# A change to a kernel

A Trainium2 kernel in raw Bass. Each change is traced through the code before it is run; then its result is given, and at the end why.

## The inputs

The reference program's inputs, by name, type and shape:

~~~text
L0_attn_hidden_states: float32 [16, 256, 128]
L0_attn_Wq: float32 [128, 128]
L0_attn_bq: float32 [128]
L0_attn_Wk: float32 [128, 128]
L0_attn_bk: float32 [128]
L0_attn_Wv: float32 [128, 128]
L0_attn_bv: float32 [128]
L0_attn_W1: float32 [128, 128]
L0_attn_b1: float32 [128]
L0_attn_W2: float32 [128, 16]
L0_attn_b2: float32 [16]
L0_ffn_router_w: float32 [32, 128]
L0_ffn_router_bias: float32 [32]
L0_ffn_gate_w: float32 [32, 128, 128]
L0_ffn_up_w: float32 [32, 128, 128]
L0_ffn_down_w: float32 [32, 128, 128]
L0_ffn_sgate_w: float32 [512, 128]
L0_ffn_sup_w: float32 [512, 128]
L0_ffn_sdown_w: float32 [128, 512]
L1_attn_ln1_g: float32 [128]
L1_attn_ln1_b: float32 [128]
L1_attn_ln2_g: float32 [128]
L1_attn_ln2_b: float32 [128]
L1_attn_time_decay: float32 [128]
L1_attn_time_first: float32 [128]
L1_attn_time_mix_k: float32 [128]
L1_attn_time_mix_v: float32 [128]
L1_attn_time_mix_r: float32 [128]
L1_attn_att_Wk: float32 [128, 128]
L1_attn_att_Wv: float32 [128, 128]
L1_attn_att_Wr: float32 [128, 128]
L1_attn_att_Wo: float32 [128, 128]
L1_attn_cm_k: float32 [128]
L1_attn_cm_r: float32 [128]
L1_attn_ffn_Wk: float32 [512, 128]
L1_attn_ffn_Wr: float32 [128, 128]
L1_attn_ffn_Wv: float32 [128, 512]
L1_ffn_shared_w1: float32 [512, 128]
L1_ffn_shared_w2: float32 [128, 512]
L1_ffn_experts_w1: float32 [8, 512, 128]
L1_ffn_experts_w2: float32 [8, 128, 512]
L1_ffn_gate_w: float32 [8, 128]
~~~

## The kernel

This version passes the check below. Parts that the changes do not touch are left out, as marked.

~~~python
import itertools
from contextlib import ExitStack
import numpy as np
import concourse.bass as bass
from concourse import mybir
F32 = mybir.dt.float32
F32R = mybir.dt.float32r
BF16 = mybir.dt.bfloat16
I32 = mybir.dt.int32
ALU = mybir.AluOpType
ACT = mybir.ActivationFunctionType
AX = mybir.AxisListType
P = 128
NB, T = 16, 256
TILES = NB * T // P
GROUPS = 8
TPG = TILES // GROUPS
GW = TPG * P
BPG = GW // T
TPB = T // P
N = TILES * P
HEADS, HD = 16, 8
HR = 32
LO, HI = 16, 16
VC = 2 * HD + 2
# ... lines 26 to 31 left out
CH_RWKV = 4
# ... lines 33 to 38 left out
FROM = 1
# ... lines 40 to 64 left out
class Chain:
    def __init__(self, eng, sem, base=0):
        self.eng, self.sem, self.base, self.n = eng, sem, base, 0
    def mark(self, ins):
        self.n += 1
        ins.then_inc(self.sem, 1)
    def wait(self):
        self.eng.wait_ge(self.sem, FROM + self.base + self.n)
    def link(self, ins):
        self.mark(ins)
        self.wait()
def build(nc, a, out):
    top = ExitStack()
    with top:
        def keep(name, cols, dt=F32, rows=P):
            return top.enter_context(nc.sbuf_tensor(name, [rows, cols], dt))
        ready, taken, spent = [], [], []
        def ready_semaphores(n):
            engines = (nc.sync, nc.scalar, nc.vector, nc.gpsimd, nc.tensor)
            for i in range(n):
                ready.append(nc.alloc_semaphore(f"ready_{next(serial)}"))
                engines[i % len(engines)].sem_inc(ready[-1], FROM)
# ... lines 87 to 90 left out
        def plain_semaphore(name):
            return nc.alloc_semaphore(f"{name}_{next(serial)}")
# ... lines 93 to 96 left out
        def renew_semaphores(pool):
            for x in spent:
                pool.sem_clear(x)
            for x in spent:
                pool.sem_inc(x, FROM)
# ... lines 102 to 105 left out
        h_tok = keep("h_tok", N)
        ident = keep("ident", P)
# ... lines 108 to 113 left out
        g_stats, g_mv = keep("g_stats", TPG * 6), keep("g_mv", TPG * 2)
# ... lines 115 to 131 left out
        def merge_steps(c, st, mean_, var_, tmp_, count):
# ... lines 133 to 136 left out
            c.wait()
# ... lines 138 to 141 left out
            c.wait()
            c.mark(nc.vector.tensor_scalar(tmp_, tmp_, count / 2, None, ALU.mult))
            yield
            c.wait()
            c.mark(nc.vector.tensor_tensor(var_, var_, tmp_, ALU.add))
            yield
            c.wait()
        def inverse_root_steps(c, y, v, tmp):
            c.mark(nc.vector.tensor_scalar(y.bitcast(I32), v.bitcast(I32), -0.5, ROOT_SEED, ALU.mult, ALU.add))
            yield
            for _ in range(ROOT_STEPS):
                c.wait()
                c.mark(nc.vector.tensor_tensor(tmp, y, y, ALU.mult))
                yield
                c.wait()
                c.mark(nc.vector.scalar_tensor_tensor(tmp, tmp, -0.5, v, ALU.mult, ALU.mult))
                yield
                c.wait()
                c.mark(nc.vector.scalar_tensor_tensor(y, tmp, 1.5, y, ALU.add, ALU.mult))
                yield
            c.wait()
# ... lines 163 to 169 left out
        def group_root_steps(c, st, mv, rstd_, var_, tmp):
# ... lines 171 to 173 left out
            c.wait()
# ... lines 175 to 177 left out
            c.wait()
            yield from inverse_root_steps(c, rstd_[:, :], var_[:, :], tmp)
        def group_stats(c, src, st):
            for t in range(TPG):
                c.mark(nc.vector.bn_stats(st[:, t * 6:t * 6 + 6], src[:, t * P:(t + 1) * P]))
        def group_root(c, src, st, mv, rstd_, var_):
            group_stats(c, src, st)
            c.wait()
            for _ in group_root_steps(c, st, mv, rstd_, var_, root_tmp[:, 0:TPG]):
                pass
        def transposes(pe, src, banks, ready, done, evacuated, which):
            for g in which:
                pe.wait_ge(ready, FROM + g + 1)
# ... lines 191 to 196 left out
        with ExitStack() as s:
            x_loaded = [semaphore("x_loaded") for _ in range(XPARTS)]
            made = semaphore("constants_made")
            with nc.Block() as block:
# ... lines 201 to 212 left out
                def _(pool):
                    nc.gpsimd.memset(ident[:, :], 0.0).then_inc(made, 1)
# ... lines 215 to 219 left out
        with ExitStack() as c_weights:
            c_in = {n: c_weights.enter_context(nc.sbuf_tensor("c_" + n, [P, a[n].shape[1]], F32)) for n in RWKV_IN}
# ... lines 222 to 226 left out
def attention0(nc, a, env):
    x_tok, y_tok, h_tok = env["x_tok"], env["y_tok"], env["h_tok"]
    ident, ones = env["ident"], env["ones"]
    phase = ExitStack()
    with phase:
# ... lines 232 to 243 left out
        with ExitStack() as s:
            def tb(name, cols, dt=F32, rows=P):
                return s.enter_context(nc.sbuf_tensor(name, [rows, cols], dt))
# ... lines 247 to 277 left out
            with nc.Block() as block:
                @block.sync
                def _(sp):
# ... lines 281 to 284 left out
                    for i, n in enumerate("qk"):
                        sp.dma_start(w_qk[:, i * P:(i + 1) * P], a["W" + n]).then_inc(weights, 16)
# ... lines 287 to 359 left out
                def _(act):
                    for rows, first in ((slice(0, HR), 0), (slice(HR, PR), HR), (slice(PR, P), 0)):
                        nc.scalar.activation(pick[rows, :].rearrange("p (h t) -> p h t", t=P),
                                             ident[rows, first:first + HEADS].unsqueeze(2).broadcast_to(
                                                 [rows.stop - rows.start, HEADS, P]), ACT.Copy).then_inc(pick_made, 1)
                    nc.scalar.activation(q_parts[PR:P, :].rearrange("p (t c) -> p t c", c=P),
                                         env["zeros"][PR:P, :].unsqueeze(1).broadcast_to([P - PR, TILES, P]),
                                         ACT.Copy).then_inc(rows_cleared, 1)
                    with act.Fori(0, GROUPS // 2) as g2:
                        for u in range(2):
                            act.wait_ge(fm_ps, FROM + g2 * 2 + u + 1)
                            nc.scalar.activation(at(h_fm, g2 * (2 * GW) + u * GW, GW), ps[6 + u][:, :],
                                                 ACT.Copy).then_inc(fm_sb, 1)
                    for n in range(2 * NTURN):
                        half, x, hq = n // NTURN, n % NTURN // (NTURN // 2), n % (NTURN // 2)
                        act.wait_ge(turned_ps, FROM + n + 1)
                        dst = rows_fm["qk"[x]][:, :].rearrange("p (b h t) -> p h b t", h=HEADS, t=HI)
                        nc.scalar.activation(
                            dst[:, hq * TPG:(hq + 1) * TPG, half * NB // 2:(half + 1) * NB // 2, :],
                            ps[2 + n % 2][:, :].rearrange("p (h b t) -> p h b t", h=TPG, t=HI),
                            ACT.Copy).then_inc(turned_sb, 1)
                    act.wait_ge(weights, FROM + WLOADS * 16)
                    for g in range(GROUPS):
# ... lines 383 to 393 left out
                        nc.scalar.activation(v_tok[:, g * GW:(g + 1) * GW], ps[7][:, :], ACT.Copy).then_inc(vt_sb, 1)
                @block.vector
                def _(dve):
# ... lines 397 to 405 left out
                    def row_roots(half):
# ... lines 407 to 412 left out
                        c.wait()
# ... lines 414 to 452 left out
                    def centre(g):
# ... lines 454 to 457 left out
                        c.wait()
# ... lines 459 to 467 left out
                        c.wait()
                        dve.sem_inc(centred, 1)
# ... lines 470 to 487 left out
        with ExitStack() as s:
            def tb(name, cols, dt=F32, rows=P):
                return s.enter_context(nc.sbuf_tensor(name, [rows, cols], dt))
# ... lines 491 to 499 left out
            rest = tb("rest", HEADS * VC)
# ... lines 501 to 523 left out
            with nc.Block() as block:
                @block.vector
                def _(dve):
# ... lines 527 to 542 left out
                    def constant_parts():
# ... lines 544 to 549 left out
                        c.wait()
# ... lines 551 to 590 left out
                    def step(b_, parity):
                        now, before = not is_at(b_, NB), not is_at(b_, 0)
# ... lines 593 to 605 left out
                def _(act):
                    act.sem_inc(qk_sb, AHEAD)
                    with act.Fori(0, NB // AHEAD) as b4_:
                        for u in range(AHEAD):
# ... lines 610 to 613 left out
                            nc.scalar.activation(hi_r[u][HR:PR, :], qn[u][HR:PR, :], ACT.Copy).then_inc(high_out, 1)
# ... lines 615 to 622 left out
                    nc.scalar.activation(k_sum[:, :], pso[1][:, 0:NB * HEADS], ACT.Copy, scale=0.5).then_inc(ksum_sb, 1)
                    with act.Fori(0, NB // 2) as b2_:
                        for u in range(2):
                            nc.scalar.activation(k_neg[u][:, :], at(k_tok, b2_ * (2 * TPB * HEADS) + u * TPB * HEADS,
                                                                    TPB * HEADS),
                                                 ACT.Copy, scale=-1.0).then_inc(neg_ready, 1)
                            for j in range(TPB):
# ... lines 630 to 641 left out
                                nc.scalar.activation(part[:, :, 0, :], cols[:, :].rearrange(
                                    "p (h r) -> p h r", r=VC), ACT.Copy).then_inc(hi_ready, 1)
# ... lines 644 to 648 left out
                                nc.scalar.activation(part[:, :, 1, :], rest[:, :].rearrange(
                                    "p (h r) -> p h r", r=VC), ACT.Copy).then_inc(mid_ready, 1)
                                signs(1).then_inc(masks_act, 1)
                @block.gpsimd
                def _(pool):
# ... lines 654 to 656 left out
                    pool.sem_inc(parted, AHEAD)
# ... lines 658 to 694 left out
                    def step(b_, parity):
                        now, before = not is_at(b_, NB), not is_at(b_, 0)
# ... lines 697 to 711 left out
                def _(pe):
                    pe.sem_inc(qk_ps, AHEAD)
# ... lines 714 to 770 left out
                    def step(b_, parity):
                        now, before = not is_at(b_, NB), not is_at(b_, 0)
# ... lines 773 to 788 left out
def routed(nc, a, env, layer):
    x_tok, y_tok, h_tok, ident = (env[n] for n in ("x_tok", "y_tok", "h_tok", "ident"))
    stats, mean, rstd, spread = (env[n] for n in ("stats", "mean", "rstd", "spread"))
    gated = layer == 0
    E, K, SH, WE = ((E0, K0, SH0, WE0), (E1, K1, CH1, WE1))[layer]
    pre = f"e{layer}_"
    LW = E + 8
    NP, PT, GPP = 2, TILES // 2, GROUPS // 2
    PE_COLS = PT * E
# ... lines 798 to 802 left out
    XB, YB, GB, LAG = 4, 4, 4 if gated else 5, 9 if gated else 6
# ... lines 804 to 817 left out
    with ExitStack() as s:
        def tb(name, cols, dt=F32, rows=P):
            return s.enter_context(nc.sbuf_tensor(pre + name, [rows, cols], dt))
        def bank(name, n=1):
# ... lines 822 to 871 left out
        G = gates[:, :].rearrange("p (t e) -> p t e", e=E)
# ... lines 873 to 893 left out
        loaded = [sem(f"loaded{i}") for i in range(XB)]
# ... lines 895 to 910 left out
        def tile(x, t):
            return x[:, t * P:(t + 1) * P]
        def group(x, g):
            return x[:, g * GW:(g + 1) * GW]
        with nc.Block() as block:
            @block.sync
            def _(sp):
# ... lines 918 to 951 left out
                if not gated:
                    for g in range(GROUPS):
                        sp.wait_ge(x_ready, FROM + g + 1)
                        sp.dma_start(env["out"][g * BPG:(g + 1) * BPG].rearrange("b (u p) c -> p b u c", p=P),
                                     group(x_tok, g).rearrange("p (b u c) -> p b u c", u=TPB, c=P)).then_inc(
# ... lines 957 to 963 left out
            def _(pool):
# ... lines 965 to 984 left out
                for part in range(NP):
                    pool.wait_ge(placed, FROM + part + 1)
                    for t in range(part * PT, (part + 1) * PT):
                        for k in range(K):
                            nc.gpsimd.indirect_dma_start(
                                out=xs[part], out_offset=bass.IndirectOffsetOnAxis(ap=rows_of[:, t * K + k:t * K + k + 1], axis=0),
                                in_=tile(h_tok, t), in_offset=None, bounds_check=ROWS - 1).then_inc(scattered[t // TPG], 16)
# ... lines 992 to 1006 left out
            def _(pe):
# ... lines 1008 to 1035 left out
                def owners(part):
                    pe.wait_ge(owner_ready, FROM + part + 1)
                    nc.tensor.matmul(ps_l[0:1, 0:P], owner[:, :], ident[:, :], start=True, stop=True).then_inc(owner_ps, 1)
# ... lines 1039 to 1109 left out
                def turn_x(q):
                    pe.wait_ge(loaded[q % XB], FROM + 16 * (q // XB + 1))
# ... lines 1112 to 1210 left out
            def _(act):
# ... lines 1212 to 1224 left out
                def turned(g):
                    act.wait_ge(fm_ps, FROM + g + 1)
                    nc.scalar.activation(h_fm[g][:, :], ps_t[:, :], ACT.Copy).then_inc(fm_sb, 1)
                def high(g):
                    act.wait_ge(fm_sb, FROM + g + 1)
                    nc.scalar.activation(h_hi[g][:, :], h_fm[g][:, :], ACT.Copy).then_inc(hi_sb, 1)
                def exps(part):
                    act.wait_ge(shifted, FROM + part + 1)
                    dst = G[:, part * PT:(part + 1) * PT]
                    nc.scalar.activation(dst, dst, ACT.Exp).then_inc(exped, 1)
# ... lines 1235 to 1290 left out
                def x_out(q):
                    act.wait_ge(x_ps, FROM + q + 1)
                    act.wait_ge(first_ps, FROM + max(q - 1, 0) * (1 if gated else TPG))
                    nc.scalar.activation((x_turned if gated else x_hi)[q % 2][:, :], bank_x(q)[:, :],
                                         ACT.Copy).then_inc(x_sb, 1)
# ... lines 1296 to 1305 left out
                def h_out(n):
                    act.wait_ge(h_ps, FROM + n + 1)
                    act.wait_ge(y_ps, FROM + max(n - TB + 1, 0))
                    nc.scalar.activation(h_turned[n % TB][:, :], bank_h(n)[:, :],
                                         ACT.Copy).then_inc(h_sb, 1)
                def y_out(q):
# ... lines 1312 to 1314 left out
                    nc.scalar.activation(y_rows[q % YB][:, :], bank_y(q)[:, :], ACT.Copy).then_inc(y_sb, 1)
# ... lines 1316 to 1337 left out
            def _(dve):
                c = Chain(dve, dve_own)
                cs, cr = Chain(dve, stats_own), Chain(dve, root_own)
                def add_x(g):
                    dve.wait_ge(y_normed, FROM + g + 1 - ADDED)
                    nc.vector.tensor_tensor(group(x_tok, g), group(x_tok, g), group(y_tok, g), ALU.add).then_inc(x_added, 1)
# ... lines 1344 to 1348 left out
                def x_scales(pair):
                    t0, t1 = 2 * pair * TPG, 2 * (pair + 1) * TPG
                    own_var, own_tmp = rstd[:, t0:t1], spread[:, t0:t1]
                    cs.wait()
# ... lines 1353 to 1355 left out
                    cr.wait()
# ... lines 1357 to 1375 left out
                def logits_in(part):
                    dve.wait_ge(logit_ps, FROM + (part + 1) * GPP)
                    src = ps_l[:, 0:PE_COLS].rearrange("p (t e) -> p t e", e=E)
# ... lines 1379 to 1385 left out
                def choose(part):
# ... lines 1387 to 1394 left out
                    c.wait()
# ... lines 1396 to 1402 left out
                    c.wait()
                    c.link(nc.vector.tensor_tensor(M, L[:, :, 0:E], R[:, :, 0:E], ALU.not_equal))
                    dve.sem_inc(mask_ready, 1)
                def shares(part):
                    g = G[:, part * PT:(part + 1) * PT]
                    dve.wait_ge(exped, FROM + part + 1)
                    c.link(nc.vector.tensor_tensor(g, g, M, ALU.mult))
                    c.link(nc.vector.tensor_reduce(total[:, :], g, axis=AX.X, op=ALU.add))
                    c.link(nc.vector.tensor_scalar(total[:, :], total[:, :], 1e-12, None, ALU.max))
                    c.link(nc.vector.reciprocal(total[:, :], total[:, :]))
                    c.link(nc.vector.tensor_tensor(g, g, total[:, :].unsqueeze(2).broadcast_to([P, PT, E]), ALU.mult))
                def bases(part):
# ... lines 1415 to 1424 left out
                    dve.sem_inc(summed, 1)
                def place(part):
# ... lines 1427 to 1434 left out
                    c.wait()
                    c.link(nc.vector.tensor_scalar(rows_of[:, t0 * K:t1 * K].rearrange("p (t k) -> p t k", k=K),
                                                   P8[:, t0:t1, 0:K], -1.0, None, ALU.add))
                    dve.sem_inc(placed, 1)
                    c.link(nc.vector.tensor_reduce(owner[:, :], below[:, :], axis=AX.X, op=ALU.add))
                    c.link(nc.vector.tensor_scalar(owner[:, :], owner[:, :], float(E - 1), float(WE), ALU.min, ALU.mult))
                    dve.sem_inc(owner_ready, 1)
                def table(part):
# ... lines 1443 to 1447 left out
                    dve.sem_inc(table_read, 1)
# ... lines 1449 to 1463 left out
                def shared_out(g):
                    dve.wait_ge(sum_ps, FROM + (g + 1) * SH)
                    nc.vector.tensor_copy(group(y_tok, g), ps_sum[g % len(ps_sum)][:, :]).then_inc(sum_out, 1)
# ... lines 1467 to 1472 left out
                dve.sem_inc(y_scaled, 1)
# ... lines 1474 to 1556 left out
                cn, residuals = Chain(dve, normed), []
                def residual(g):
                    y = group(y_tok, g)
                    dve.wait_ge(combined, FROM + (g + 1) * TPG)
                    g_stats, g_mv, g_rstd = env["g_stats"], env["g_mv"], env["g_rstd"]
                    env["group_stats"](cn, y, g_stats)
                    yield
                    cn.wait()
# ... lines 1565 to 1571 left out
                    cn.wait()
                    nc.vector.tensor_tensor(group(x_tok, g), group(x_tok, g), y, ALU.add).then_inc(x_ready, 1)
# ... lines 1574 to 1628 left out
def rwkv(nc, a, env):
    x_tok, y_tok, h_tok, ident = env["x_tok"], env["y_tok"], env["h_tok"], env["ident"]
    stats, mean, spread, root_tmp = (env[n] for n in ("stats", "mean", "spread", "root_tmp"))
    g_stats, g_mv, g_rstd, g_var = (env[n] for n in ("g_stats", "g_mv", "g_rstd", "g_var"))
    W1T = T + 1
    KINDS = 4
    names = ("k", "v", "r")
    with ExitStack() as s:
        def tb(name, cols, dt=F32, rows=P):
            return s.enter_context(nc.sbuf_tensor("c_" + name, [rows, cols], dt))
# ... lines 1639 to 1642 left out
        def b3(x, n=T):
            return x.rearrange("p (b t) -> p b t", t=n)
        sem = lambda n: env["semaphore"]("c_" + n)
        vec = env["c_in"]
        mats = {**vec, **{n: tb(n, CH_RWKV * P) for n in ("ffn_Wk", "ffn_Wv")}}
        rest_of = {n: tb(n + "_rest", 1) for n in ("time_mix_k", "time_mix_v", "time_mix_r", "cm_k", "cm_r")}
        now_W, was_W = ({n: tb(f"{x}_W{n}", P) for n in names} for x in ("now", "was"))
        decay, w_row = tb("decay", 1), tb("w_row", T)
        roots, root_of = tb("roots", 2 * TILES), tb("root_of", 2 * TILES)
        rstd, scale1 = roots[:, 0:TILES], roots[:, TILES:2 * TILES]
# ... lines 1653 to 1660 stand in the diff
        ex = pair("ex", KINDS * GW)
        wkv = pair("wkv", GW)
        a_st, b_st, num, den = tb("a_st", BPG * W1T), tb("b_st", BPG * W1T), tb("num", GW), tb("den", GW)
        kk = [tb(f"kk{i}", GW) for i in range(CH_RWKV)]
        gate, prod = tb("gate", GW), tb("prod", GW)
        ps_t = [bank(f"t{i}") for i in range(2)]
        ps_kvr = [bank(f"kvr{i}") for i in range(2)]
        ps_f = [bank(f"f{i}") for i in range(2)]
        ps_o, ps_v = bank("o"), bank("v")
        GPP, PT, GB = GROUPS // 2, TILES // 2, 2 * TPG
        rows_of0, weight0 = env["rows_of0"], env["weight0"]
        got = [tb(f"got{i}", K0 * P) for i in range(GB)]
        t_stats = tb("t_stats", TPG * 6)
        t_mv, t_rstd, t_var, t_shift = tb("t_mv", TPG * 2), tb("t_rstd", TPG), tb("t_var", TPG), tb("t_shift", TPG)
        t_tmp = tb("t_tmp", TPG)
# ... lines 1676 to 1682 stand in the diff
        gaps_made, widened, exped, wkv_ready, o_ps, o_sb = map(
            sem, ("gaps_made", "widened", "exped", "wkv_ready", "o_ps", "o_sb"))
        scaled2, rows2, fm2_ps, xc_ready, f_mixed = map(
            sem, ("scaled2", "rows2", "fm2_ps", "xc_ready", "f_mixed"))
        f_ps, f_sb, squared, v_ps, prod_ready, y_out, stats_done = map(
            sem, ("f_ps", "f_sb", "squared", "v_ps", "prod_ready", "y_out", "stats_done"))
# ... lines 1689 to 1693 left out
        FJ = CH_RWKV + 1
        def group(x, g):
            return x[:, g * GW:(g + 1) * GW]
        def tile(x, g, t):
            return x[:, (g * TPG + t) * P:(g * TPG + t + 1) * P]
        def col(x, g, t):
            return x[:, g * TPG + t:g * TPG + t + 1]
        with nc.Block() as block:
            @block.sync
            def _(sp):
                for n in ("ffn_Wk", "ffn_Wv"):
                    sp.dma_start(mats[n][:, :], a[n]).then_inc(loaded, 16)
                sp.wait_ge(loaded, FROM + 32)
            @block.vector
            def _(dve):
                c0 = Chain(dve, chain0)
                for x in (xa, xc):
                    for u in range(2):
                        c0.mark(nc.vector.memset(b3(x[u][:, :], W1T)[:, :, 0:1], 0.0))
                nc.vector.memset(b3(peak[:, :], W1T)[:, :, 0:1], NEVER)
                nc.vector.memset(b3(a_st[:, :], W1T)[:, :, 0:1], 0.0)
                nc.vector.memset(b3(b_st[:, :], W1T)[:, :, 0:1], 0.0)
                c0.mark(nc.vector.memset(w_row[:, :], 0.0))
                def row_scales(t0, t1):
                    cols = slice(t0, t1)
                    var = spread[:, cols]
                    env["merge_stats"](c0, stats[:, t0 * 6:t1 * 6], mean[:, cols], var, root_tmp[:, 0:t1 - t0], P // 2)
# ... lines 1721 to 1723 left out
                    c0.mark(nc.vector.tensor_scalar(of[:, 0], var, 1.0 / P, LN_EPS, ALU.mult, ALU.add))
                    c0.link(nc.vector.tensor_scalar(of[:, 1], var, (1.0 + LN_EPS) / P, LN_EPS * LN_EPS, ALU.mult, ALU.add))
                    yield
                    yield from env["inverse_root_steps"](c0, y, of, tmp)
                    c0.mark(nc.vector.scalar_tensor_tensor(shift0[:, cols], mean[:, cols], -1.0, rstd[:, cols], ALU.mult,
                                                           ALU.mult))
                    c0.link(nc.vector.scalar_tensor_tensor(shift1[:, cols], mean[:, cols], -1.0, scale1[:, cols], ALU.mult,
                                                           ALU.mult))
                    dve.sem_inc(scaled1, 1)
                for _ in row_scales(0, TILES // 2):
                    pass
                for n in rest_of:
                    c0.mark(nc.vector.tensor_scalar(rest_of[n][:, :], vec[n][:, :], -1.0, 1.0, ALU.mult, ALU.add))
                c0.wait()
                dve.sem_inc(rests_made, 1)
                for n in names:
                    W = mats["att_W" + n][:, :]
                    c0.mark(nc.vector.tensor_scalar(now_W[n][:, :], W, vec["time_mix_" + n][:, :], None, ALU.mult))
# ... lines 1742 to 1761 stand in the diff
                    was = b3(peak[:, :], W1T)[:, :, 0:T]
                    dve.wait_ge(kvr_sb, FROM + 3 * g + 1)
                    dve.wait_ge(gaps_made, FROM + g)
                    for i in range(BPG):
                        cp.mark(nc.vector.tensor_tensor_scan(peak[:, i * W1T + 1:(i + 1) * W1T], w_row[:, :],
                                                             k[:, i * T:(i + 1) * T], NEVER, ALU.add, ALU.max))
                    cp.wait()
                    dve.wait_ge(widened, FROM + g)
                    nc.vector.scalar_tensor_tensor(b3(gaps[:, :]), k3, vec["time_first"][:, :], was, ALU.add,
                                                   ALU.subtract).then_inc(gaps_made, 1)
                def output_sums(g):
# ... lines 1773 to 1775 left out
                    for i in range(BPG):
                        cols = slice(i * T, (i + 1) * T)
                        co.mark(nc.vector.tensor_tensor_scan(b_st[:, i * W1T + 1:(i + 1) * W1T], carry[:, cols],
# ... lines 1779 to 1781 left out
                    co.wait()
                    co.mark(nc.vector.tensor_tensor(b3(den[:, :]), b3(keep_), b3(b_st[:, :], W1T)[:, :, 0:T], ALU.mult))
# ... lines 1784 to 1786 left out
                    co.wait()
                    co.mark(nc.vector.tensor_tensor(den[:, :], den[:, :], put, ALU.add))
                    yield
                    for i in range(BPG):
                        cols = slice(i * T, (i + 1) * T)
                        co.mark(nc.vector.tensor_tensor_scan(a_st[:, i * W1T + 1:(i + 1) * W1T], carry[:, cols],
                                                             add[:, cols], 0.0, ALU.mult, ALU.add))
                        yield
                    co.wait()
                    co.mark(nc.vector.tensor_tensor(b3(num[:, :]), b3(keep_), b3(a_st[:, :], W1T)[:, :, 0:T], ALU.mult))
# ... lines 1797 to 1799 left out
                    co.wait()
                    co.mark(nc.vector.tensor_tensor(num[:, :], num[:, :], put, ALU.add))
                    yield
                def output_ratio(g):
                    co.mark(nc.vector.reciprocal(den[:, :], den[:, :]))
                    co.wait()
                    co.link(nc.vector.scalar_tensor_tensor(num[:, :], kvr["r"][g % 2][:, :], 1.0, num[:, :], ALU.add, ALU.mult))
# ... lines 1807 to 1815 stand in the diff
                    yield
                    cn.wait()
                    yield from env["group_root_steps"](cn, g_stats, g_mv, g_rstd, g_var, mid_tmp[:, :])
                    nc.vector.scalar_tensor_tensor(shift2[:, :], g_mv[:, :].rearrange("p (t s) -> p t s", s=2)[:, :, 0], -1.0,
                                                   g_rstd[:, :], ALU.mult, ALU.mult).then_inc(scaled2, 1)
                def product(g):
                    dve.wait_ge(v_ps, FROM + g + 1)
                    dve.wait_ge(f_sb, FROM + FJ * (g + 1))
                    dve.wait_ge(y_out, FROM + g)
                    nc.vector.scalar_tensor_tensor(prod[:, :], gate[:, :], 1.0, ps_v[:, :], ALU.add,
# ... lines 1826 to 1831 stand in the diff
                    dve.wait_ge(y_out, FROM + g + 1)
                    for t in range(TPG):
                        o = (g * TPG + t) * 6
                        nc.vector.bn_stats(stats[:, o:o + 6], tile(y_tok, g, t)).then_inc(stats_done, 1)
                        yield
                ct = Chain(dve, tail_own)
                def gathered_in(j):
# ... lines 1839 to 1850 left out
                    ct.wait()
                    dve.sem_inc(combined, TPG)
                    env["group_stats"](ct, group(y_tok, g), t_stats)
                def tail_root(j):
                    ct.wait()
# ... lines 1856 to 1858 left out
                def tail_added(j):
                    g = GPP + j
                    dve.wait_ge(t_normed, FROM + j + 1)
                    ct.mark(nc.vector.tensor_tensor(group(x_tok, g), group(x_tok, g), group(y_tok, g), ALU.add))
                    yield
                    ct.wait()
# ... lines 1865 to 1868 left out
                    ct.wait()
                ce, cs = Chain(dve, front_own), Chain(dve, front_stats)
                def front_root(st, mean_, var, tmp_, shift_, done, cols):
# ... lines 1872 to 1874 left out
                    ce.wait()
                    yield from env["inverse_root_steps"](ce, var, tmp_, root_tmp[:, cols])
                    nc.vector.scalar_tensor_tensor(shift_, mean_, -1.0, var, ALU.mult, ALU.mult).then_inc(done, 1)
                def front_y():
                    dve.wait_ge(stats_done, FROM + PT)
                    yield from front_root(stats[:, 0:PT * 6], mean[:, 0:PT], scale_y1[:, 0:PT], spread[:, 0:PT],
                                          shift_y1[:, 0:PT], front_scaled, slice(0, PT))
                def front_x(half):
                    t0, t1 = half * PT // 2, (half + 1) * PT // 2
                    cs.wait()
                    yield from front_root(stats[:, t0 * 6:t1 * 6], mean[:, t0:t1], x_rstd[:, t0:t1], spread[:, t0:t1],
                                          shift_x1[:, t0:t1], front_ready, slice(t0, t1))
                def front_added(*which):
                    for g in which:
                        dve.wait_ge(front_normed, FROM + g + 1)
                        nc.vector.tensor_tensor(group(x_tok, g), group(x_tok, g), group(y_tok, g),
# ... lines 1891 to 1903 left out
                for n in range(GROUPS + 3):
                    now = 0 <= n - 1 < GROUPS
                    together(output_sums(n - 1) if now else iter(()), tail_root(n - 1) if 0 <= n - 1 < GPP else iter(()),
                             front_y() if n == GROUPS - 1 else iter(()))
                    if n >= 3:
# ... lines 1909 to 1916 stand in the diff
                        peaks(n)
                    together(attended(n - 1) if now else iter(()), second_stream(n),
                             front_x(0) if n == GROUPS + 1 else iter(()), front_added(2, 3) if n == GROUPS + 1 else iter(()))
                    if n == GROUPS + 1:
                        together(front_x(1))
# ... lines 1922 to 1926 left out
            def _(act):
                nc.scalar.activation(decay[:, :], vec["time_decay"][:, :], ACT.Exp).then_inc(derived, 1)
                def rows_in(g):
                    act.wait_ge(scaled1, FROM + (1 if g < GPP else (g - GPP) // 2 + 2))
                    for t in range(TPG):
                        last = nc.scalar.activation(tile(y_tok, g, t), tile(x_tok, g, t), ACT.Identity,
                                                    bias=col(shift1, g, t), scale=col(scale1, g, t))
                    last.then_inc(rows1, 1)
                    for t in range(TPG):
# ... lines 1936 to 1948 stand in the diff
                    nc.scalar.activation(b3(xa[g % 2][:, :], W1T)[:, :, 1:W1T], b3(ps_t[0][:, :]), ACT.Identity,
                                         bias=vec["ln1_b"][:, :], scale=vec["ln1_g"][:, :]).then_inc(xa_ready, 1)
                def kvr_in(g):
                    act.wait_ge(wkv_ready, FROM + max(g - 1, 0))
                    for i, n in enumerate(names):
                        act.wait_ge(kvr_ps, FROM + 3 * g + i + 1)
                        nc.scalar.activation(kvr[n][g % 2][:, :], ps_kvr[(3 * g + i) % 2][:, :],
                                             ACT.Tanh if n == "r" else ACT.Copy,
                                             scale=0.5 if n == "r" else 1.0).then_inc(kvr_sb, 1)
                def feed(g):
                    act.wait_ge(v_ps, FROM + g)
                    for i in range(FJ):
                        j = FJ * g + i
                        act.wait_ge(f_ps, FROM + j + 1)
                        if i < CH_RWKV:
                            nc.scalar.activation(kk[i][:, :], ps_f[j % 2][:, :], ACT.Relu).then_inc(f_sb, 1)
                        else:
                            act.wait_ge(prod_ready, FROM + g)
                            nc.scalar.activation(gate[:, :], ps_f[j % 2][:, :], ACT.Tanh, scale=0.5).then_inc(f_sb, 1)
# ... lines 1968 to 1970 left out
                def exps(g):
                    act.wait_ge(gaps_made, FROM + g + 1)
                    e = ex[g % 2]
                    nc.scalar.activation(e[:, 0:GW], gaps[:, :], ACT.Relu, bias=turn_back[:, :])
                    nc.scalar.activation(e[:, GW:2 * GW], gaps[:, :], ACT.Relu, scale=-1.0)
                    nc.scalar.activation(e[:, 2 * GW:3 * GW], gaps[:, :], ACT.Relu, bias=turn_at[:, :], scale=-1.0)
# ... lines 1977 to 1983 stand in the diff
                                                    bias=shift2[:, t:t + 1], scale=g_rstd[:, t:t + 1])
# ... lines 1985 to 1991 stand in the diff
                    act.wait_ge(front_scaled, FROM + 1)
                    for t in range(TPG):
                        last = nc.scalar.activation(tile(y_tok, g, t), tile(y_tok, g, t), ACT.Identity,
                                                    bias=col(shift_y1, g, t), scale=col(scale_y1, g, t))
                    last.then_inc(front_normed, 1)
                def front_norm_x(g):
                    act.wait_ge(front_ready, FROM + g // 2 + 1)
                    for t in range(TPG):
                        last = nc.scalar.activation(tile(h_tok, g, t), tile(x_tok, g, t), ACT.Identity,
                                                    bias=col(shift_x1, g, t), scale=col(x_rstd, g, t))
                    last.then_inc(front_rows, 1)
                def tail_normed(j):
                    g = GPP + j
                    act.wait_ge(t_scaled, FROM + j + 1)
                    for t in range(TPG):
                        last = nc.scalar.activation(tile(y_tok, g, t), tile(y_tok, g, t), ACT.Identity,
                                                    bias=t_shift[:, t:t + 1], scale=t_rstd[:, t:t + 1])
# ... lines 2009 to 2012 left out
                for n in range(GROUPS + 2):
                    if n < GROUPS:
                        kvr_in(n)
                    if n + 1 < GROUPS:
                        rows_in(n + 1)
                    if 0 <= n - 1 < GPP:
                        tail_normed(n - 1)
                    if n + 1 < GROUPS:
# ... lines 2021 to 2032 stand in the diff
                    if n == GROUPS:
                        front_norm_y(GPP - 1)
                for g in range(2):
                    front_norm_x(g)
                act.wait_ge(front_rows, FROM + 2)
# ... lines 2038 to 2049 left out
            def _(pe):
                def turn(src, g, ready, bank_, read, done):
                    pe.wait_ge(ready, FROM + g + 1)
                    pe.wait_ge(read, FROM + g)
                    for t in range(TPG):
                        last = nc.tensor.transpose(bank_[:, t * P:(t + 1) * P], tile(src, g, t), ident[:, :])
                    last.then_inc(done, 1)
                def key_value_gate(g):
                    now, was = (b3(xa[g % 2][:, :], W1T)[:, :, i:i + T] for i in (1, 0))
                    pe.wait_ge(xa_ready, FROM + g + 1)
                    for i, n in enumerate(names):
                        j = 3 * g + i
                        pe.wait_ge(kvr_sb, FROM + max(j - 1, 0))
                        nc.tensor.matmul(ps_kvr[j % 2][:, :], now_W[n][:, :], now, start=True, stop=False)
                        nc.tensor.matmul(ps_kvr[j % 2][:, :], was_W[n][:, :], was, start=False,
# ... lines 2065 to 2088 stand in the diff
                    for i in range(CH_RWKV):
                        pe.wait_ge(squared, FROM + CH_RWKV * g + i + 1)
                        for t in range(TPG):
                            o = slice(t * P, (t + 1) * P)
                            last = nc.tensor.matmul(ps_v[:, o], kk[i][:, o], mats["ffn_Wv"][:, i * P:(i + 1) * P],
                                                    start=(i == 0 and t == 0), stop=(i == CH_RWKV - 1),
                                                    skip_group_check=True)
                    last.then_inc(v_ps, 1)
                turn(y_tok, 0, rows1, ps_t[0], xa_ready, fm1_ps)
                pe.wait_ge(weights_made, FROM + 1)
                for n in range(GROUPS + 2):
                    if n < GROUPS:
                        key_value_gate(n)
                    if n + 1 < GROUPS:
# ... lines 2103 to 2108 stand in the diff
                        attention_out(n - 1)
                    if 0 <= n - 2 < GROUPS:
                        feed_in(n - 2, range(3, FJ))
                        feed_out(n - 2)
                    if 0 <= n - 1 < GROUPS:
                        turn(y_tok, n - 1, rows2, ps_t[1], xc_ready, fm2_ps)
def laid_out(d):
# ... lines 2116 to 2129 left out
    for n in ("ln1_g", "ln1_b", "ln2_g", "ln2_b", "time_decay", "time_first", "time_mix_k", "time_mix_v",
              "time_mix_r", "cm_k", "cm_r"):
        w[n] = f("L1_attn_" + n).reshape(P, 1)
    for n in ("att_Wk", "att_Wv", "att_Wr", "att_Wo", "ffn_Wk", "ffn_Wr"):
        w[n] = f("L1_attn_" + n).T
    w["ffn_Wv"] = f("L1_attn_ffn_Wv").T.reshape(CH_RWKV, P, P).transpose(1, 0, 2).reshape(P, -1)
# ... lines 2136 to 2152 left out
~~~

## The check

Each version is built for the chip and then run in the instruction-level simulator with its race detector on. The run must end, and the outputs must be finite and agree with the reference within bounds. A version can fail by a data race, a semaphore race, a deadlock, NaN or inf, wrong values, a read of memory that it has not written, or a refusal by the build. The simulator fills memory that was never written with NaN and refuses most reads of bytes that still belong to an earlier tile. The race detector takes semaphore waits and drains, with what follows from them, as order. Queue order serves between TensorE's matmuls and transposes, except in the row-tile case below; on another engine it does not order a compute instruction's write after an earlier compute instruction's read, whatever the distance. It also counts as data races, when nothing orders them, two engines on one PSUM bank and 32-partition quadrant, reads included; two matmuls from different row tiles of one tiling mode into one bank and quadrant; and two Pool instructions in which different Q7 cores both read or both write the same 16 partitions, the cores being counted from each operand's start partition. A wait on an engine's compute instruction covers its earlier compute instructions. Most reads of SBUF or PSUM bytes last written under another tensor's name are refused, padding included.

## Change 1, to the kernel above

~~~diff
--- before.py
+++ after.py
@@ -1653,8 +1653,7 @@
         shift1, shift0 = tb("shift1", TILES), tb("shift0", TILES)
         shift2, mid_tmp = tb("shift2", TPG), tb("mid_tmp", TPG)
         xa, xc = pair("xa", BPG * W1T), pair("xc", BPG * W1T)
-        f_mix = {n: tb("f_mix_" + n, GW) for n in "kr"}
-        rest = {n: tb("rest_of_" + n, GW) for n in ("cm_k", "cm_r")}
+        now_F, was_F = ({n: tb(f"{x}_F{n}", c) for n, c in (("k", CH_RWKV * P), ("r", P))} for x in ("now", "was"))
         kvr = {n: pair(n, GW) for n in names}
         peak, gaps = tb("peak", BPG * W1T), tb("gaps", GW)
         turn_at, turn_back = tb("turn_at", 1), tb("turn_back", 1)
@@ -1676,7 +1675,6 @@
         gathered = [env["plain_semaphore"](f"c_gathered{i}") for i in range(GB)]
         combined, tail_own, t_scaled, t_normed = map(sem, ("combined", "tail_own", "t_scaled", "t_normed"))
         shared2, rests_made, weights_made = map(sem, ("shared2", "rests_made", "weights_made"))
-        FEEDS = ("cm_k", "cm_r")
         loaded, derived, chain0, scaled1 = map(sem, ("loaded", "derived", "chain0", "scaled1"))
         rows1, h_rows, fm1_ps, xa_ready, kvr_ps, kvr_sb = map(
             sem, ("rows1", "h_rows", "fm1_ps", "xa_ready", "kvr_ps", "kvr_sb"))
@@ -1742,20 +1740,19 @@
                     c0.mark(nc.vector.tensor_scalar(was_W[n][:, :], W, rest_of["time_mix_" + n][:, :], None, ALU.mult))
                 c0.wait()
                 dve.sem_inc(weights_made, 1)
+                dve.wait_ge(loaded, FROM + 32)
+                for n in now_F:
+                    W = mats["ffn_W" + n][:, :]
+                    c0.mark(nc.vector.tensor_scalar(now_F[n][:, :], W, vec["cm_" + n][:, :], None, ALU.mult))
+                    c0.mark(nc.vector.tensor_scalar(was_F[n][:, :], W, rest_of["cm_" + n][:, :], None, ALU.mult))
+                c0.wait()
+                dve.sem_inc(weights_made, 1)
                 dve.wait_ge(derived, FROM + 1)
                 c0.link(nc.vector.tensor_scalar(decay[:, :], decay[:, :], -1.0, None, ALU.mult))
                 c0.mark(nc.vector.tensor_scalar(w_row[:, :], w_row[:, :], decay[:, :], None, ALU.add))
                 c0.link(nc.vector.tensor_tensor(turn_at[:, :], decay[:, :], vec["time_first"][:, :], ALU.add))
                 c0.link(nc.vector.tensor_scalar(turn_back[:, :], turn_at[:, :], -1.0, None, ALU.mult))
                 cp, co, cn = (Chain(dve, x) for x in (peak_own, out_own, norm_own))
-                def mixed(src, name, dst):
-                    return nc.vector.scalar_tensor_tensor(b3(dst[:, :]), b3(src[:, :], W1T)[:, :, 1:W1T], vec[name][:, :],
-                                                          b3(rest[name][:, :]), ALU.mult, ALU.add)
-                def ffn_mix(g):
-                    dve.wait_ge(shared2, FROM + g + 1)
-                    dve.wait_ge(f_ps, FROM + FJ * g)
-                    for n in "kr":
-                        mixed(xc[g % 2], "cm_" + n, f_mix[n]).then_inc(f_mixed, 1)
                 def peaks(g):
                     k = kvr["k"][g % 2]
                     k3 = b3(k[:, :])
@@ -1807,9 +1804,6 @@
                     nc.vector.scalar_tensor_tensor(wkv[g % 2][:, :], num[:, :], 0.5, den[:, :], ALU.mult,
                                                    ALU.mult).then_inc(wkv_ready, 1)
                 def attended(g):
-                    dve.wait_ge(o_ps, FROM + g + 1)
-                    dve.wait_ge(h_rows, FROM + g + 1)
-                    nc.vector.tensor_tensor(group(h_tok, g), ps_o[:, :], group(h_tok, g), ALU.add).then_inc(o_sb, 1)
                     dve.wait_ge(o_sb, FROM + g + 1)
                     dve.wait_ge(rows2, FROM + g)
                     env["group_stats"](cn, group(h_tok, g), g_stats)
@@ -1826,6 +1820,7 @@
                                                    ALU.mult).then_inc(prod_ready, 1)
                 def rows_out(g):
                     dve.wait_ge(prod_ready, FROM + g + 1)
+                    dve.wait_ge(o_sb, FROM + g + 1)
                     nc.vector.scalar_tensor_tensor(group(y_tok, g), prod[:, :], 0.5, group(h_tok, g), ALU.mult,
                                                    ALU.add).then_inc(y_out, 1)
                     yield
@@ -1909,8 +1904,6 @@
                         product(n - 3)
                     if n == GROUPS + 1:
                         together(front_added(0, 1))
-                    if 0 <= n - 2 < GROUPS:
-                        ffn_mix(n - 2)
                     if now:
                         output_ratio(n - 1)
                     if n < GROUPS:
@@ -1936,13 +1929,6 @@
                         last = nc.scalar.activation(tile(h_tok, g, t), tile(x_tok, g, t), ACT.Identity,
                                                     bias=col(shift0, g, t), scale=col(rstd, g, t))
                     last.then_inc(h_rows, 1)
-                def shares(g, src, names_, ready, used):
-                    act.wait_ge(ready, FROM + g + 1)
-                    act.wait_ge(used, FROM + len(names_) * g)
-                    for n in names_:
-                        last = nc.scalar.activation(b3(rest[n][:, :]), b3(src[g % 2][:, :], W1T)[:, :, 0:T], ACT.Identity,
-                                                    scale=rest_of[n][:, :])
-                    return last
                 def turned_in(g):
                     act.wait_ge(fm1_ps, FROM + g + 1)
                     act.wait_ge(kvr_ps, FROM + 3 * max(g - 1, 0))
@@ -1977,7 +1963,11 @@
                     nc.scalar.activation(e[:, 3 * GW:4 * GW], gaps[:, :], ACT.Relu).then_inc(widened, 1)
                     act.wait_ge(widened, FROM + g + 1)
                     nc.scalar.activation(e[:, :], e[:, :], ACT.Exp, scale=-1.0).then_inc(exped, 1)
+                def summed_rows(g):
+                    act.wait_ge(o_ps, FROM + g + 1)
+                    nc.scalar.activation(group(h_tok, g), ps_o[:, :], ACT.Copy).then_inc(o_sb, 1)
                 def rows_mid(g):
+                    act.wait_ge(o_sb, FROM + g + 1)
                     act.wait_ge(scaled2, FROM + g + 1)
                     for t in range(TPG):
                         last = nc.scalar.activation(tile(y_tok, g, t), tile(h_tok, g, t), ACT.Identity,
@@ -1985,7 +1975,7 @@
                     last.then_inc(rows2, 1)
                 def turned_mid(g):
                     act.wait_ge(fm2_ps, FROM + g + 1)
-                    act.wait_ge(f_mixed, FROM + 2 * max(g - 1, 0))
+                    act.wait_ge(f_ps, FROM + FJ * max(g - 1, 0))
                     nc.scalar.activation(b3(xc[g % 2][:, :], W1T)[:, :, 1:W1T], b3(ps_t[1][:, :]), ACT.Identity,
                                          bias=vec["ln2_b"][:, :], scale=vec["ln2_g"][:, :]).then_inc(xc_ready, 1)
                 def front_norm_y(g):
@@ -2021,12 +2011,13 @@
                         turned_in(n + 1)
                     if n >= 2:
                         feed(n - 2)
+                    if 0 <= n - 1 < GROUPS:
+                        summed_rows(n - 1)
                     if n < GROUPS:
                         exps(n)
                     if 0 <= n - 1 < GROUPS:
                         rows_mid(n - 1)
                         turned_mid(n - 1)
-                        shares(n - 1, xc, FEEDS, xc_ready, f_mixed).then_inc(shared2, 1)
                     if n == GROUPS - 1:
                         for g in range(GPP - 1):
                             front_norm_y(g)
@@ -2065,24 +2056,31 @@
                                          stop=True).then_inc(kvr_ps, 1)
                 def attention_out(g):
                     pe.wait_ge(wkv_ready, FROM + g + 1)
+                    pe.wait_ge(h_rows, FROM + g + 1)
                     pe.wait_ge(o_sb, FROM + g)
                     for t in range(TPG):
                         o = slice(t * P, (t + 1) * P)
-                        last = nc.tensor.matmul(ps_o[:, o], wkv[g % 2][:, o], mats["att_Wo"][:, :], start=True, stop=True)
+                        nc.tensor.matmul(ps_o[:, o], wkv[g % 2][:, o], mats["att_Wo"][:, :], start=True, stop=False)
+                        last = nc.tensor.matmul(ps_o[:, o], ident[:, :], tile(h_tok, g, t), start=False, stop=True)
                     last.then_inc(o_ps, 1)
                 def feed_in(g, chunks):
                     for i in chunks:
                         j = FJ * g + i
-                        pe.wait_ge(f_mixed, FROM + 2 * g + (2 if i == CH_RWKV else 1))
+                        pe.wait_ge(xc_ready, FROM + g + 1)
                         pe.wait_ge(f_sb, FROM + max(j - 1, 0))
                         if i < CH_RWKV:
-                            last = nc.tensor.matmul(ps_f[j % 2][:, :], mats["ffn_Wk"][:, i * P:(i + 1) * P], f_mix["k"][:, :],
-                                                    start=True, stop=True)
+                            now, was = (b3(xc[g % 2][:, :], W1T)[:, :, u:u + T] for u in (1, 0))
+                            hid = slice(i * P, (i + 1) * P)
+                            nc.tensor.matmul(ps_f[j % 2][:, :], now_F["k"][:, hid], now, start=True, stop=False)
+                            last = nc.tensor.matmul(ps_f[j % 2][:, :], was_F["k"][:, hid], was,
+                                                    start=False, stop=True)
                         else:
                             for t in range(TPG):
                                 o = slice(t * P, (t + 1) * P)
-                                last = nc.tensor.matmul(ps_f[j % 2][:, o], f_mix["r"][:, o], mats["ffn_Wr"][:, :],
-                                                        start=True, stop=True)
+                                at_ = t * P // T * W1T + t * P % T
+                                now, was = (xc[g % 2][:, at_ + u:at_ + u + P] for u in (1, 0))
+                                nc.tensor.matmul(ps_f[j % 2][:, o], now, now_F["r"][:, :], start=True, stop=False)
+                                last = nc.tensor.matmul(ps_f[j % 2][:, o], was, was_F["r"][:, :], start=False, stop=True)
                         last.then_inc(f_ps, 1)
                 def feed_out(g):
                     pe.wait_ge(prod_ready, FROM + g)
@@ -2103,6 +2101,7 @@
                         turn(y_tok, n + 1, rows1, ps_t[0], xa_ready, fm1_ps)
                     if n == 2:
                         pe.wait_ge(loaded, FROM + 32)
+                        pe.wait_ge(weights_made, FROM + 2)
                     if 0 <= n - 2 < GROUPS:
                         feed_in(n - 2, range(0, 3))
                     if 0 <= n - 1 < GROUPS:
~~~

### Trace

1. Hunks in order.
 - Tensors: `f_mix` and `rest` (four of GW) go. `now_F`, `was_F` come, with k 512 wide and r 128 wide.
 - `FEEDS` goes.
 - DVE setup: a wait on `loaded`, four `tensor_scalar` writes to now_F/was_F, and a second `weights_made` increment. `mixed` and `ffn_mix` go.
 - `attended`: the waits on o_ps and h_rows and the add into h_tok go.
 - `rows_out`: new wait on o_sb.
 - The DVE loop drops ffn_mix.
 - ACT: `shares` goes, `summed_rows` comes (reads ps_o, writes h_tok, increments o_sb), `rows_mid` waits on o_sb, and `turned_mid` waits on f_ps instead of f_mixed. The ACT loop follows.
 - PE: `attention_out` accumulates h_tok through ident. `feed_in` uses xc and the split weights. One wait on weights_made is added.

2. Constants: TILES 32, TPG 4, GW 512, BPG 2, W1T 257, FJ 5. Space: 4·512·4 = 8192 B leave and 2·(512+128)·4 = 5120 B arrive, so SBUF use falls. The names c_now_Fk, c_now_Fr and the was_ pair differ from c_now_Wk.

3. Who writes the new weights' inputs? `mats["ffn_Wk"]` arrives by the first of two sync DMAs on `loaded`. `dve.wait_ge(loaded, FROM + 32)` demands both full counts, and the Trainium skill's DMA page says only the full count means that all data has landed. ffn_Wr and cm_k/cm_r come from `c_in`, as the old ffn code read them. `rest_of` is made under `c0.mark` and closed by `c0.wait()` before `rests_made`. The loop over now_F visits k and r: shapes [128,512] and [128,128] match their sources, and the [P,1] SBUF scalar is legal on VectorE.

4. Can the two weights_made increments be confused? Both come from DVE in order, each after `c0.wait()`. The PE waits FROM+1 before its loop and FROM+2 at n == 2, ahead of feed_in(0). The second can be met only by both. All four products are marked, so the wait before the increment covers them.

5. Algebra of the mix. Old: f_mix = xc[t]·cm + xc[t-1]·(1-cm), contracted over the partition. New: (W·cm)ᵀ on now plus (W·(1-cm))ᵀ on was. W's rows are the input channel, the same partition that cm scales. For k, now is columns 1..256 and was 0..255 of each 257-wide row; N is 2·256 = 512, one bank.
 For r, `at_ = t * P // T * W1T + t * P % T` evaluates left to right: t=0 gives 0; t=1: 0+128; t=2: 257+0; t=3: 257+128 = 385. The last now slice ends at 385+1+128 = 514 = 2·257. No slice crosses a batch edge and none overruns. An odd fp32 start is still 4-byte aligned.

6. Column 0 of each row of xc is read by PE directly now. Is it written? `c0.mark(nc.vector.memset(b3(x[u]...)[:, :, 0:1], 0.0))` covers xa and xc for both u, and weights_made follows a c0.wait that includes those marks. ACT writes only 1:W1T, so the zero stays.

7. PSUM flags. Within one bank the r chunk issues start(t), accumulate(t), start(t+1). The start of t+1 clears the bits of the whole bank, yet the data of t is final by then. The accumulate of t finds its columns' bits set by its own start, so it adds. The PSUM page of the Trainium skill states that bits are cleared, not data. The same holds in ps_o. Each group closes before the next opens, so none is open across another.

8. attention_out: `ident[:, :]` stationary and `tile(h_tok, g, t)` moving give h_tok itself, [128,128] tokens by channels, matching wkvᵀ·Wo. Both operands are in SBUF at full K.
 h_tok(g) has been written: `pe.wait_ge(h_rows, FROM + g + 1)`, incremented on the last activation of rows_in(g). Does ACT overwrite h_tok(g) while PE reads it? `act.wait_ge(o_ps, FROM + g + 1)` stands before the write, and o_ps sits on the last matmul. Does PE rewrite ps_o under ACT's read? For g=1 it waits for o_sb FROM+1, which is summed_rows(0). DVE no longer touches that bank.

9. DVE readers of h_tok: attended(g) waits o_sb FROM+g+1, and rows_out(g) does too. ACT's rows_mid(g) also waits o_sb for its own earlier write. Later `front_norm_x` rewrites h_tok only after front_ready from DVE, and DVE sets that at n = 9 at the earliest. Groups 0 and 1 were then read long before; the exact second_stream order is in omitted lines that the change leaves alone, and the DVE reads stay in their former places.

10. What hung on the removed waits?
 - DVE's o_ps wait ordered the write of `wkv[g % 2]` in output_ratio(g) after PE's read of g-2. Now attended(g-1) waits o_sb FROM+g, set by an activation behind o_ps FROM+g, so the order carries over.
 - DVE's h_rows wait ordered front_added's write of x_tok after ACT's read in rows_in. o_sb comes from a later ACT instruction, so that holds.
 - y_tok(g) in rows_out(g) against PE's turn(g): product(g) waits v_ps FROM+g+1. feed_out(g) runs at PE n=g+2 and the turn at n=g+1, so it is ordered.
 - gate and kk keep their prod_ready and v_ps waits.

11. xc reuse. turned_mid(g) writes xc[g%2] and must follow feed_in(g-2). `FROM + FJ * max(g - 1, 0)`: g=0 and g=1 give FROM; g=2 gives 5, all of feed_in(0); g=7 gives 30, groups 0 to 5. f_ps is on the last matmul of each chunk, so both reads are covered. feed_in(g) waits xc_ready FROM+g+1, one increment per group. ps_f keeps its f_sb wait: j=2 needs 1, the evacuation of j=0.

12. Is there a cycle? Trip n=0: no group behind it. Trip n=1: DVE output_ratio(0) needs exps(0), done at ACT n=0; PE attention_out(0) follows; ACT summed_rows(0), then exps(1), which needs peaks(1). DVE runs peaks(1) before attended(0), so it does not wait on o_sb first.
 Middle trip n=4: ACT feed(2) needs all five chunks. PE makes three, then attention_out(3), then two. attention_out(3) needs wkv_ready 4, h_rows 4 (rows_in(3), ACT n=2) and o_sb 3 (ACT n=3). DVE reaches output_ratio(3) after product(1), whose f_sb 10 and v_ps 2 date from trip 3. feed(2)'s gate needs prod_ready 2, which is that product. Then come summed_rows(3), exps(4), attended(3), rows_mid(3), turn(3), turned_mid(3), whose f_ps 10 has long been met.
 Last trips: n=8 runs summed_rows(7) against attention_out(7); n=9 runs feed(7) against feed_in(7), with xc_ready 8 from n=8. Nothing closes a loop.

13. Leftovers: f_mixed and shared2 stay allocated without users in the printed lines, and every printed wait on them is gone. The first h_rows increment needs rows_in(0) before ACT's loop; that call is in omitted lines, and PE's opening turn needs its rows1 likewise.

14. Weighing: no printed line leaves an access unordered, a count short or an operand illegal. The riskiest new access is ACT's overwrite of h_tok(g) just after PE's identity matmul reads it, closed by `act.wait_ge(o_ps, FROM + g + 1)`. Next is the reuse of xc, closed by the f_ps wait. The forecast is that the version passes.

Verdict before the run: it passes the check (chance of passing: 90 in 100).

### Result

The version passed the check. It also gave the right result on a Trainium2 chip.

## Why change 1 passed

A near version failed with a data race:

~~~text
PsumBankConflict: PSUM bank conflict (core 0): Activation READ(c_ps_o) and the earlier DVE READ(c_ps_o) both use PSUM bank 6, partitions 0-31, and nothing orders them: the earlier instruction is DVE instruction #1206 and engine Activation is only synchronized with DVE instructions through #1202.
Prior Instruction I-9845 : DVE BNStats out=[dt.float32@g_stats_set+18:[[24, 128], [1, 6]]] in=[dt.float32@c_ps_o_set+384:[[512, 128], [1, 128]]]  update:S[ready_96]++1
Current Instruction I-10923 : ACT Activation wait:S[ready_80]>=2 out=[dt.float32@h_tok_set:[[4096, 128], [1, 512]]] in=[dt.float32@c_ps_o_set:[[512, 128], [1, 512]], 0, 1, 0] func=ActivationFunctionType.Copy  update:S[ready_81]++1
~~~

From that version to this one:

~~~diff
--- before.py
+++ after.py
@@ -1805,7 +1805,7 @@
                                                    ALU.mult).then_inc(wkv_ready, 1)
                 def attended(g):
-                    dve.wait_ge(o_ps, FROM + g + 1)
+                    dve.wait_ge(o_sb, FROM + g + 1)
                     dve.wait_ge(rows2, FROM + g)
-                    env["group_stats"](cn, ps_o[:, :], g_stats)
+                    env["group_stats"](cn, group(h_tok, g), g_stats)
                     yield
                     cn.wait()
@@ -2012,8 +2012,9 @@
                     if n >= 2:
                         feed(n - 2)
+                    if 0 <= n - 1 < GROUPS:
+                        summed_rows(n - 1)
                     if n < GROUPS:
                         exps(n)
                     if 0 <= n - 1 < GROUPS:
-                        summed_rows(n - 1)
                         rows_mid(n - 1)
                         turned_mid(n - 1)
@@ -2058,5 +2059,4 @@
                     pe.wait_ge(h_rows, FROM + g + 1)
                     pe.wait_ge(o_sb, FROM + g)
-                    pe.wait_ge(scaled2, FROM + g)
                     for t in range(TPG):
                         o = slice(t * P, (t + 1) * P)
~~~

The easiest place to break is `ps_o`. In this version ACT alone empties it: `summed_rows` waits for `o_ps`, copies the bank to `h_tok` and increments `o_sb`. DVE's `attended` then waits `dve.wait_ge(o_sb, FROM + g + 1)` and takes its statistics from `group(h_tok, g)`, so DVE never reads the bank. PE refills it only after `pe.wait_ge(o_sb, FROM + g)`, and its read of `h_tok` ends before ACT overwrites it, because ACT waits for `o_ps`.

The near version had `env["group_stats"](cn, ps_o[:, :], g_stats)` behind a wait on `o_ps` and one on `rows2` of the group before, and neither waits for ACT's copy of this group. ACT's copy waited on the same event, so nothing ordered the two readers. The message shows this: the DVE BNStats at `c_ps_o_set+384` (t = 3) is #1206, while Activation is ordered with DVE only through #1202. ACT's `ready_80` >= 2 is `o_ps` for g = 0.

The deciding rule is that two engines may not be on one PSUM bank and 32-partition quadrant unordered, reads included. The check and the message state it, and the Trainium skill's PSUM page measured the collision of a ScalarE read with a VectorE read on trn2. The near version on a chip: not run.

The trace in hindsight. The forecast was right. Step 8 decided the PSUM side with "DVE no longer touches that bank" and the `o_ps` and `o_sb` waits; step 9 put DVE's readers behind `o_sb`. The pass settles, for the simulator, the doubts that rested on left-out lines: the `second_stream` order in step 9 and the unprinted first `rows_in` in step 13. The chip result adds that the values came out right there. Step 14 ranked the overwrite of `h_tok` first; the near run shows the shared read of `ps_o` was the closer danger, which step 8 had closed.

To carry over. When the emptying of a PSUM bank moves to another engine, list every remaining reader of that bank. Two readers of one bank and 32-partition quadrant on different engines that wait only for the producer are unordered and conflict; letting one wait for the other or read the SBUF copy cures it.
